# A change to a kernel

A Trainium2 kernel in Tile for eight cores. Each change is traced through the code before it is run; then its result is given, and at the end why.

## The inputs

From the reference program:

~~~python
kernel_name = 'mk_seq_preln_d1_jaxref_r8_267e6a'
~~~

The reference program's inputs, by name, type and shape, before any split over the cores:

~~~text
L0_attn_x: bfloat16 [32, 256, 128]
L0_attn_Wz: bfloat16 [128, 128]
L0_attn_bz: bfloat16 [128]
L0_attn_Wh: bfloat16 [128, 128]
L0_attn_bh: bfloat16 [128]
L0_ffn_ln_g: bfloat16 [128]
L0_ffn_ln_b: bfloat16 [128]
L0_ffn_abel_w: bfloat16 [128, 128]
L0_ffn_abel_b: bfloat16 [128]
L0_ffn_gate_w_moe: bfloat16 [128, 8]
L0_ffn_gate_b_moe: bfloat16 [8]
L0_ffn_w1: bfloat16 [8, 128, 512]
L0_ffn_b1: bfloat16 [8, 512]
L0_ffn_w2: bfloat16 [8, 512, 128]
L0_ffn_b2: bfloat16 [8, 128]
L0_ffn_gens: bfloat16 [3, 128, 128]
L0_ffn_mix_w: bfloat16 [256, 1]
L0_ffn_mix_b: bfloat16 [1]
~~~

## The kernel

This version passes the check below.

~~~python
import concourse.bass as bass
import concourse.tile as tile
from concourse import mybir
from concourse.replica_groups import get_cc_xor_peer_info
F32 = mybir.dt.float32
BF16 = mybir.dt.bfloat16
U32 = mybir.dt.uint32
AF = mybir.ActivationFunctionType
OP = mybir.AluOpType
EPS = 1e-5
NB = 4
DEG = 13
K0 = 3
C = 64
def input_shard_spec():
    return {"L0_attn_x": (("core_a", "core_b", "hbm"), None, None)}
class Plan:
    def __init__(self, slots, ready, free):
        self.ops, self.writer, self.slots = [], {}, slots
        self.ready, self.free = ready, free
    def op(self, eng, dur, fn, r=(), w=(), pr=0, alloc=None, rel=None, lat=0.0):
        deps = []
        for k in r:
            deps.append(self.writer[k] if k in self.writer else float(self.ready[k]))
        o = dict(eng=eng, dur=dur, fn=fn, deps=deps, pr=(pr, len(self.ops)), alloc=alloc, rel=rel, lat=lat)
        self.ops.append(o)
        for k in w:
            self.writer[k] = o
        return o
    def order(self):
        free = dict(self.free)
        slots = {k: [0.0] * n for k, n in self.slots.items()}
        todo, done = list(self.ops), []
        while todo:
            best = None
            cand = {}
            for o in todo:
                if "rt" not in o:
                    if any(isinstance(d, dict) and "end" not in d for d in o["deps"]):
                        continue
                    o["rt"] = max([0.0] + [d if isinstance(d, float) else
                                           d["end"] + d["lat"] + (0.06 if d["eng"] == o["eng"] else 0.11) for d in o["deps"]])
                if o["alloc"] and not slots[o["alloc"]]:
                    continue
                t = max(o["rt"], free[o["eng"]], min(slots[o["alloc"]]) if o["alloc"] else 0.0)
                cand.setdefault(o["eng"], []).append((t, o))
                if best is None or t < best:
                    best = t
            assert best is not None, "no operation can start"
            eng = next(e for e, c in cand.items() if min(t for t, _ in c) == best)
            o = min((o for t, o in cand[eng] if t <= best + 0.03), key=lambda o: o["pr"])
            t = max(best, o["rt"])
            o["start"], o["end"] = t, t + o["dur"]
            free[eng] = o["end"]
            if o["alloc"]:
                slots[o["alloc"]].remove(min(slots[o["alloc"]]))
            if o["rel"]:
                slots[o["rel"]].append(o["end"] + 0.1)
            todo.remove(o)
            done.append(o)
        return sorted(done, key=lambda o: o["start"])
def kernel(tc, ins, outs):
    nc = tc.nc
    ins = {k: v[:] for k, v in ins.items()}
    out = outs[0][:]
    x_in = ins["L0_attn_x"]
    with (
        tc.sbuf_pool(name="const", bufs=1) as cp,
        tc.sbuf_pool(name="work", bufs=2) as wp,
        tc.tile_pool(name="scratch", bufs=1, space=bass.MemoryType.DRAM) as dp,
        tc.psum_pool(name="psf", bufs=1) as psf,
        tc.psum_pool(name="psh", bufs=2) as psh,
        tc.psum_pool(name="psy", bufs=2) as psy,
        tc.manual_schedule(),
    ):
        nc.scalar.preload_act_table_set("gelu_and_others")
        xt = [cp.tile([128, 2, 128], BF16, name=f"x{b}") for b in range(NB)]
        xv = [x_in[b].rearrange("(p j) d -> p j d", j=2) for b in range(NB)]
        wzr = cp.tile([128, 128], BF16, name="wzr")
        whr = cp.tile([128, 128], BF16, name="whr")
        gens = cp.tile([128, 3, 128], BF16, name="gens")
        awg = cp.tile([128, 136], BF16, name="awg")
        bzr = cp.tile([1, 128], BF16, name="bzr")
        bias = cp.tile([128, 264], BF16, name="bias")
        rows = cp.tile([5, 128], BF16, name="rows")
        b1r = cp.tile([8, 512], BF16, name="b1r")
        hmb = cp.tile([128, 1], BF16, name="hmb")
        b2z = cp.tile([128, 2, 128], BF16, name="b2z")
        w1 = [cp.tile([128, 4, 512], BF16, name=f"w1_{q}") for q in range(2)]
        w2 = [cp.tile([128, 4, 4, 128], BF16, name=f"w2_{q}") for q in range(2)]
        ones_f = cp.tile([128, 128], F32, name="ones_f")
        ident = cp.tile([128, 128], BF16, name="ident")
        mhalf = cp.tile([128, 4], F32, name="mhalf")
        ones = cp.tile([128, 128], BF16, name="ones")
        half = cp.tile([128, 256], BF16, name="half")
        kw = [cp.tile([128, 128], BF16, name=f"kw{h}") for h in range(2)]
        umat = cp.tile([128, 128], BF16, name="umat")
        iota8 = cp.tile([128, 8], F32, name="iota8")
        iotac = cp.tile([128, C], BF16, name="iotac")
        sidx = cp.tile([128, 1], F32, name="sidx")
        bh = cp.tile([128, 264], BF16, name="bh")
        for b in range(NB):
            nc.sync.dma_start(out=xt[b][:], in_=xv[b])
        nc.scalar.dma_start(out=wzr[:], in_=ins["L0_attn_Wz"][:, :])
        nc.scalar.dma_start(out=whr[:], in_=ins["L0_attn_Wh"][:, :])
        nc.scalar.dma_start(out=gens[:], in_=ins["L0_ffn_gens"].rearrange("g i j -> i g j"))
        nc.vector.memset(ones_f[:], 1.0)
        nc.vector.memset(half[:], 0.5)
        nc.gpsimd.affine_select(out=ident[:], in_=ones_f[:], pattern=[[-1, 128]], base=0,
                                channel_multiplier=1, compare_op=OP.is_equal, fill=0.0)
        nc.vector.memset(mhalf[:], -0.5)
        nc.vector.memset(bias[:], 0.0)
        nc.gpsimd.dma_start(out=bzr[:], in_=ins["L0_attn_bz"].unsqueeze(0))
        nc.gpsimd.dma_start(out=bias[0:1, 0:128], in_=ins["L0_attn_bh"].unsqueeze(0))
        nc.sync.dma_start(out=rows[0:1, :], in_=ins["L0_ffn_ln_g"].unsqueeze(0))
        nc.sync.dma_start(out=rows[1:2, :], in_=ins["L0_ffn_ln_b"].unsqueeze(0))
        nc.sync.dma_start(out=rows[2:4, :], in_=ins["L0_ffn_mix_w"].rearrange("(a p) o -> a (p o)", a=2))
        nc.sync.dma_start(out=rows[4:5, :], in_=ins["L0_ffn_abel_b"].unsqueeze(0))
        nc.sync.dma_start(out=awg[:, 0:128], in_=ins["L0_ffn_abel_w"][:, :])
        nc.sync.dma_start(out=awg[:, 128:136], in_=ins["L0_ffn_gate_w_moe"][:, :])
        nc.sync.dma_start(out=bias[0:1, 128:256], in_=ins["L0_ffn_abel_b"].unsqueeze(0))
        nc.sync.dma_start(out=bias[0:1, 256:264], in_=ins["L0_ffn_gate_b_moe"].unsqueeze(0))
        nc.sync.dma_start(out=b1r[:], in_=ins["L0_ffn_b1"][:, :])
        for q in range(2):
            nc.sync.dma_start(out=w1[q][:], in_=ins["L0_ffn_w1"][4 * q:4 * q + 4].rearrange("e d f -> d e f"))
            nc.sync.dma_start(out=w2[q][:], in_=ins["L0_ffn_w2"][4 * q:4 * q + 4].rearrange("e (p c) d -> p e c d", c=4))
        warm = psh.tile([128, 512], F32, tag="h", name="warm")
        for i in range(12):
            nc.tensor.matmul(warm[:, 0:256], half[:, 0:128], half[:], start=True, stop=True)
        for h in range(2):
            nc.vector.memset(kw[h][:], 0.0)
        nc.vector.memset(b2z[:], 0.0)
        nc.vector.memset(ones[:], 1.0)
        for hj in range(2):
            for pr in range(2):
                r0 = 64 * hj + 32 * pr + 8
                nc.sync.dma_start(out=b2z[r0:r0 + 8, pr, :], in_=ins["L0_ffn_b2"][:, :])
        nc.sync.dma_start(out=hmb[:], in_=ins["L0_ffn_mix_b"].unsqueeze(0).to_broadcast([128, 1]))
        ready = dict(x0=2.1, x1=2.85, x2=3.55, x3=4.6, wz=2.65, wh=3.35, gens=4.5, bz=3.55, bh=4.6, rows=5.7, awg=6.4,
                     bias=7.5, b1r=8.2, w1_0=9.7, w2_0=11.3, w1_1=12.8, w2_1=14.4, b2z=15.0, hmb=15.1, ident=1.6, const=1.0)
        eng0 = dict(DVE=2.05, ACT=3.4, Pool=3.0, PE=3.2, SP=14.0)
        K = Plan(dict(t0=1, z0=1, t1=1, z1=1, h=2, y=2, hh=4), ready, eng0)
        D = {}
        V, S, G, T = nc.vector, nc.scalar, nc.gpsimd, nc.tensor
        def pe(cols, n=1):
            return (max(cols, 50) / 1.95 + 6 * n) / 1000.0
        wT = cp.tile([128, 2, 128], BF16, name="wT")
        cols = cp.tile([128, 8], F32, name="cols")
        b1c = cp.tile([128, 4, 8], F32, name="b1c")
        hmf = cp.tile([128, 1], F32, name="hmf")
        m2c = cp.tile([128, 1], BF16, name="m2c")
        NI = cp.tile([128, 129], BF16, name="NI")
        def f():
            D["wps"] = psf.tile([128, 2, 128], BF16, tag="z1", name="wps")
            T.transpose(D["wps"][:, 0, :], wzr[:], ident[:])
            T.transpose(D["wps"][:, 1, :], whr[:], ident[:])
        K.op("PE", pe(256, 2), f, r=["wz", "wh", "ident"], w=["wps"], pr=0, alloc="z1")
        K.op("ACT", 0.158, lambda: S.activation(wT[:, 0, :], D["wps"][:, 0, :], AF.Copy), r=["wps"], w=["wTa"], pr=0)
        K.op("ACT", 0.158, lambda: S.activation(wT[:, 1, :], D["wps"][:, 1, :], AF.Copy, scale=0.5), r=["wps", "wTa"], w=["wT"], pr=0, rel="z1")
        def f():
            D["bzp"] = psf.tile([128, 1], F32, tag="t1", name="bzp")
            T.matmul(D["bzp"][:], bzr[:], half[0:1, 0:1], start=True, stop=True)
        K.op("PE", 0.15, f, r=["bz"], w=["bzp"], pr=0.5, alloc="t1")
        K.op("DVE", 0.07, lambda: V.tensor_copy(out=cols[:, 5:6], in_=D["bzp"][:]), r=["bzp"], w=["hbz"], pr=0.5, rel="t1")
        def f():
            D["cps"] = psf.tile([128, 8], BF16, tag="z0", name="cps")
            T.transpose(D["cps"][:, 0:5], rows[:], ident[0:5, 0:5])
        K.op("PE", 0.15, f, r=["rows", "ident", "tpe0"] if False else ["rows", "ident"], w=["cps"], pr=2.5, alloc="z0")
        K.op("DVE", 0.07, lambda: V.tensor_copy(out=cols[:, 0:5], in_=D["cps"][:, 0:5]), r=["cps"], w=["cols"], pr=2.5, rel="z0")
        K.op("DVE", 0.07, lambda: V.tensor_copy(out=m2c[:], in_=cols[:, 3:4]), r=["cols"], w=["m2c"], pr=9)
        K.op("DVE", 0.07, lambda: V.tensor_copy(out=NI[:, 128:129], in_=cols[:, 2:3]), r=["cols"], w=["NIc"], pr=9)
        K.op("DVE", 0.07, lambda: V.tensor_scalar(out=hmf[:], in0=hmb[:], scalar1=0.5, scalar2=None, op0=OP.mult), r=["hmb"], w=["hmf"], pr=9)
        K.op("Pool", 0.26, lambda: G.tensor_scalar(out=NI[:, 0:128], in0=ident[:], scalar1=-1.0, scalar2=0.0, op0=OP.mult, op1=OP.add),
             r=["ident"], w=["NI"], pr=9)
        def f():
            G.affine_select(out=umat[:], in_=ones_f[:], pattern=[[1, 128]], base=0, channel_multiplier=-1, compare_op=OP.is_ge, fill=0.0)
            G.iota(iota8[:], [[1, 8]], base=0, channel_multiplier=0, allow_small_or_imprecise_dtypes=True)
            G.iota(iotac[:], [[1, C]], base=1, channel_multiplier=0, allow_small_or_imprecise_dtypes=True)
            G.iota(sidx[:], [[0, 1]], base=1, channel_multiplier=1, allow_small_or_imprecise_dtypes=True)
        K.op("Pool", 0.52, f, w=["iota"], pr=3)
        K.op("DVE", 0.07, lambda: V.tensor_scalar(out=sidx[C:128, :], in0=sidx[C:128, :], scalar1=-float(C), scalar2=None, op0=OP.add),
             r=["iota"], w=["sidx"], pr=9)
        def f():
            D["b1p"] = psf.tile([128, 4, 8], BF16, tag="z1", name="b1p")
            b1v = b1r[:].rearrange("e (p c) -> e c p", c=4)
            for c in range(4):
                T.transpose(D["b1p"][:, c, :], b1v[:, c, :], ident[0:8, 0:8])
        K.op("PE", 0.2, f, r=["b1r", "ident"], w=["b1p"], pr=6, alloc="z1")
        K.op("DVE", 0.1, lambda: V.tensor_copy(out=b1c[:], in_=D["b1p"][:]), r=["b1p"], w=["b1c"], pr=5, rel="z1")
        xnT = cp.tile([128, 1024], BF16, name="xnT")
        m8 = [cp.tile([128, 4, 8], F32, name=f"m8_{h}") for h in range(2)]
        ix = [cp.tile([128, 4, 8], U32, name=f"ix_{h}") for h in range(2)]
        xh, abT, base = {}, {}, {}
        def front(b, pr):
            n = lambda k: f"{k}.{b}"
            t_, z_ = f"t{b % 2}", f"z{b % 2}"
            x = xt[b]
            mk = lambda k, s, d: cp.tile(s, d, name=f"{k}{b}")
            st, mv, ve, rs = mk("st", [128, 2, 6], F32), mk("mv", [128, 2, 2], F32), mk("ve", [128, 2], F32), mk("rs", [128, 2], F32)
            xn, x1T = mk("xn", [128, 2, 128], BF16), mk("x1T", [128, 128, 2], BF16)
            th, aa, bb, hs = mk("th", [128, 256], F32), mk("aa", [128, 256], F32), mk("bb", [128, 256], F32), mk("hs", [128, 256], BF16)
            x1, st2, mv2 = mk("x1_", [128, 2, 128], F32), mk("st2_", [128, 2, 6], F32), mk("mv2_", [128, 2, 2], F32)
            v2, r2 = mk("v2_", [128, 4], F32), mk("r2_", [128, 4], F32)
            xh[b], abT[b], base[b] = mk("xh", [128, 2, 128], BF16), mk("abT", [128, 2, 128], BF16), mk("base", [128, 2, 128], F32)
            r1p, mr, bs, ab = mk("r1p", [128, 2], F32), mk("mr", [128, 2], F32), mk("bs", [128, 2, 128], F32), mk("ab", [128, 2, 128], F32)
            op = K.op
            for j in range(2):
                op("DVE", 0.202, lambda j=j: V.bn_stats(out=st[:, j, :], in_=x[:, j, :]), r=[f"x{b}"], w=[n(f"st{j}")], pr=pr)
            for j in range(2):
                op("DVE", 0.075, lambda j=j: V.bn_aggr(out=mv[:, j, :], in_=st[:, j, :]), r=[n(f"st{j}")], w=[n(f"mv{j}")], pr=pr)
            op("DVE", 0.07, lambda: V.tensor_scalar(out=ve[:], in0=mv[:, :, 1], scalar1=EPS, scalar2=None, op0=OP.add),
               r=[n("mv0"), n("mv1")], w=[n("ve")], pr=pr)
            op("Pool", 0.664, lambda: G.tensor_tensor(out=rs[:], in0=ve[:], in1=mhalf[:, 0:2], op=OP.pow), r=[n("ve")], w=[n("rs")], pr=pr)
            for j in range(2):
                op("DVE", 0.223, lambda j=j: V.tensor_scalar(out=xn[:, j, :], in0=x[:, j, :], scalar1=mv[:, j, 0:1], scalar2=rs[:, j:j + 1],
                                                             op0=OP.subtract, op1=OP.mult), r=[n("rs")], w=[n(f"xn{j}")], pr=pr)
            def f():
                D[n("tp")] = psf.tile([128, 2, 128], BF16, tag=t_, name="tp")
                for j in range(2):
                    T.transpose(D[n("tp")][:, j, :], xn[:, j, :], ident[:])
            op("PE", pe(256, 2), f, r=[n("xn0"), n("xn1"), "ident"], w=[n("tp")], pr=pr, alloc=t_)
            op("ACT", 0.264, lambda: S.activation(x1T[:].rearrange("d p j -> d j p"), D[n("tp")][:], AF.Copy), r=[n("tp")], w=[n("x1T")], pr=pr, rel=t_)
            rhs = x1T[:].rearrange("d p j -> d (p j)")
            def f():
                D[n("zh")] = psf.tile([128, 2, 256], F32, tag=z_, name="zh")
                T.matmul(D[n("zh")][:, 0, :], wT[:, 0, :], rhs, start=True, stop=True)
            op("PE", pe(256), f, r=[n("x1T"), "wT"], w=[n("zh0")], pr=pr, alloc=z_)
            def f():
                T.matmul(D[n("zh")][:, 1, :], wT[:, 1, :], rhs, start=True, stop=False)
                T.matmul(D[n("zh")][:, 1, :], bias[:, 0:128], half[:], start=False, stop=True)
            op("PE", pe(512, 2), f, r=[n("zh0"), "bh"], w=[n("zh1")], pr=pr)
            op("ACT", 0.358, lambda: S.activation(th[:], D[n("zh")][:, 0, :], AF.Tanh, bias=cols[:, 5:6], scale=0.5),
               r=[n("zh0"), "hbz", n("zh1")], w=[n("th")], pr=pr)
            op("Pool", 0.363, lambda: G.tensor_scalar(out=aa[:], in0=th[:], scalar1=-0.5, scalar2=0.5 + 1e-8, op0=OP.mult, op1=OP.add),
               r=[n("th")], w=[n("aa")], pr=pr)
            op("DVE", 0.335, lambda: V.scalar_tensor_tensor(out=bb[:], in0=th[:], scalar=1.0, in1=D[n("zh")][:, 1, :], op0=OP.add, op1=OP.mult),
               r=[n("th"), n("zh1")], w=[n("bb")], pr=pr, rel=z_)
            op("DVE", 0.582, lambda: V.tensor_tensor_scan(out=hs[:], data0=aa[:], data1=bb[:], initial=0.0, op0=OP.mult, op1=OP.add),
               r=[n("aa"), n("bb")], w=[n("hs")], pr=pr)
            hv = hs[:].rearrange("e (p j) -> e j p", j=2)
            def f():
                D[n("hp")] = psf.tile([128, 2, 128], F32, tag=t_, name="hp")
                for j in range(2):
                    T.matmul(D[n("hp")][:, j, :], ident[:], x[:, j, :], start=True, stop=False)
                    T.matmul(D[n("hp")][:, j, :], hv[:, j, :], ident[:], start=False, stop=True)
            op("PE", pe(512, 4), f, r=[n("hs")], w=[n("hp")], pr=pr, alloc=t_)
            for j in range(2):
                op("DVE", 0.202, lambda j=j: V.bn_stats(out=st2[:, j, :], in_=D[n("hp")][:, j, :]), r=[n("hp")], w=[n(f"st2{j}")], pr=pr)
            op("ACT", 0.264, lambda: S.activation(x1[:], D[n("hp")][:], AF.Copy), r=[n("hp"), n("st20"), n("st21")], w=[n("x1")], pr=pr, rel=t_)
            for j in range(2):
                op("DVE", 0.075, lambda j=j: V.bn_aggr(out=mv2[:, j, :], in_=st2[:, j, :]), r=[n(f"st2{j}")], w=[n(f"mv2{j}")], pr=pr)
            def f():
                V.tensor_scalar(out=v2[:, 0:2], in0=mv2[:, :, 1], scalar1=1.0 + EPS, scalar2=EPS * EPS, op0=OP.mult, op1=OP.add)
                V.tensor_scalar(out=v2[:, 2:4], in0=mv2[:, :, 1], scalar1=EPS, scalar2=None, op0=OP.add)
            op("DVE", 0.14, f, r=[n("mv20"), n("mv21")], w=[n("v2")], pr=pr)
            op("Pool", 0.983, lambda: G.tensor_tensor(out=r2[:], in0=v2[:], in1=mhalf[:], op=OP.pow), r=[n("v2")], w=[n("r2")], pr=pr)
            for j in range(2):
                op("DVE", 0.256, lambda j=j: V.tensor_scalar(out=xh[b][:, j, :], in0=x1[:, j, :], scalar1=mv2[:, j, 0:1], scalar2=r2[:, j:j + 1],
                                                             op0=OP.subtract, op1=OP.mult), r=[n("r2"), n("x1")], w=[n(f"xh{j}")], pr=pr)
            def f():
                D[n("tp2")] = psf.tile([128, 256], BF16, tag=t_, name="tp2")
                for j in range(2):
                    T.transpose(D[n("tp2")][:, j * 128:(j + 1) * 128], xh[b][:, j, :], ident[:])
            op("PE", pe(256, 2), f, r=[n("xh0"), n("xh1")], w=[n("tp2")], pr=pr, alloc=t_)
            nT = xnT[:, b * 256:(b + 1) * 256]
            op("DVE", 0.319, lambda: V.tensor_scalar(out=nT, in0=D[n("tp2")][:], scalar1=cols[:, 0:1], scalar2=cols[:, 1:2], op0=OP.mult, op1=OP.add),
               r=[n("tp2"), "cols"], w=[n("xnT")], pr=pr, rel=t_)
            def f():
                D[n("ag")] = psf.tile([128, 2, 136], F32, tag=t_, name="ag")
                for j in range(2):
                    T.matmul(D[n("ag")][:, j, :], xnT[:, b * 256 + j * 128: b * 256 + (j + 1) * 128], awg[:], start=True, stop=False)
                    T.matmul(D[n("ag")][:, j, :], ones[:], bias[:, 128:264], start=False, stop=True)
            op("PE", pe(544, 4), f, r=[n("xnT"), "awg", "bias"], w=[n("ag")], pr=pr, alloc=t_)
            def f():
                D[n("at")] = psf.tile([128, 256], F32, tag=z_, name="at")
                T.matmul(D[n("at")][:], awg[:, 0:128], nT, start=True, stop=True)
            op("PE", pe(256), f, r=[n("xnT"), "awg"], w=[n("at")], pr=pr + 0.2, alloc=z_)
            h, q = b // 2, 2 * (b % 2)
            def f():
                for j in range(2):
                    V.max(out=m8[h][:, q + j, :], in_=D[n("ag")][:, j, 128:136])
                for j in range(2):
                    V.max_index(out=ix[h][:, q + j, :], in_max=m8[h][:, q + j, :], in_values=D[n("ag")][:, j, 128:136])
            op("DVE", 0.36, f, r=[n("ag")], w=[n("ix")], pr=pr)
            op("ACT", 0.264, lambda: S.activation(ab[:], D[n("ag")][:, :, 0:128], AF.Gelu), r=[n("ag"), n("ix")], w=[n("ab")], pr=pr + 0.3, rel=t_)
            op("ACT", 0.358, lambda: S.activation(abT[b][:].rearrange("p j d -> p (j d)"), D[n("at")][:], AF.Gelu, bias=cols[:, 4:5]),
               r=[n("at")], w=[n("abT")], pr=pr + 0.3, rel=z_)
            def f():
                G.tensor_scalar(out=r1p[:], in0=r2[:, 2:4], scalar1=1.0, scalar2=1.0, op0=OP.mult, op1=OP.add)
                G.tensor_tensor(out=mr[:], in0=mv2[:, :, 0], in1=r2[:, 2:4], op=OP.mult)
                G.tensor_scalar(out=mr[:], in0=mr[:], scalar1=-1.0, scalar2=0.0, op0=OP.mult, op1=OP.add)
            op("Pool", 0.3, f, r=[n("r2")], w=[n("mr")], pr=pr + 5)
            for j in range(2):
                op("Pool", 0.421, lambda j=j: G.tensor_scalar(out=bs[:, j, :], in0=x1[:, j, :], scalar1=r1p[:, j:j + 1], scalar2=mr[:, j:j + 1],
                                                              op0=OP.mult, op1=OP.add), r=[n("mr"), n("x1")], w=[n(f"bs{j}")], pr=pr + 5)
            op("Pool", 0.679, lambda: G.tensor_tensor(out=base[b][:], in0=bs[:], in1=ab[:], op=OP.add), r=[n("ab"), n("bs0"), n("bs1")], w=[n("base")], pr=pr + 5)
        kd = [dp.tile([128, 128], BF16, name=f"kd{h}") for h in range(2)]
        kb = [cp.tile([128, 2, 1024], BF16, name=f"kb{h}") for h in range(2)]
        keyv = [kw[h][:].rearrange("p (j b q) -> p b j q", j=2, b=2) for h in range(2)]
        kT = [cp.tile([128, 128], BF16, name=f"kT{h}") for h in range(2)]
        def route(h, pr):
            n = lambda k: f"{k}.h{h}"
            mkt = lambda k, s, d: cp.tile(s, d, name=f"{k}h{h}")
            ixf, oh, mk = mkt("ixf", [128, 4, 2], F32), mkt("oh", [128, 4, 2, 8], F32), mkt("mk", [128, 4, 8], BF16)
            dl, tw, ww, ow = mkt("dl", [128, 4], F32), mkt("tw", [128, 4], F32), mkt("ww", [128, 4, 2], F32), mkt("ow", [128, 4, 2, 8], F32)
            op = K.op
            ixs = [f"ix.{2 * h}", f"ix.{2 * h + 1}"]
            op("DVE", 0.075, lambda: V.tensor_copy(out=ixf[:], in_=ix[h][:, :, 0:2]), r=ixs, w=[n("ixf")], pr=pr)
            op("DVE", 0.075, lambda: V.tensor_tensor(out=dl[:], in0=m8[h][:, :, 0], in1=m8[h][:, :, 1], op=OP.subtract), r=ixs, w=[n("dl")], pr=pr)
            op("ACT", 0.097, lambda: S.activation(tw[:], dl[:], AF.Tanh, scale=0.5), r=[n("dl")], w=[n("tw")], pr=pr)
            op("DVE", 0.135, lambda: V.tensor_tensor(out=oh[:], in0=iota8[:].unsqueeze(1).unsqueeze(1).to_broadcast([128, 4, 2, 8]),
                                                     in1=ixf[:].unsqueeze(3).to_broadcast([128, 4, 2, 8]), op=OP.is_equal), r=[n("ixf"), "iota"], w=[n("oh")], pr=pr)
            op("DVE", 0.102, lambda: V.tensor_tensor(out=mk[:], in0=oh[:, :, 0, :], in1=oh[:, :, 1, :], op=OP.add), r=[n("oh")], w=[n("mk")], pr=pr)
            def f():
                D[n("cum")] = psf.tile([128, 4, 8], F32, tag="t0", name="cum")
                T.matmul(D[n("cum")][:].rearrange("p a e -> p (a e)"), umat[:], mk[:].rearrange("p a e -> p (a e)"), start=True, stop=True)
            op("PE", 0.05, f, r=[n("mk"), "iota"], w=[n("cum")], pr=pr, alloc="t0")
            def f():
                V.tensor_scalar(out=ww[:, :, 0], in0=tw[:], scalar1=0.5, scalar2=0.5, op0=OP.mult, op1=OP.add)
                V.tensor_scalar(out=ww[:, :, 1], in0=tw[:], scalar1=-0.5, scalar2=0.5, op0=OP.mult, op1=OP.add)
            op("DVE", 0.142, f, r=[n("tw")], w=[n("ww")], pr=pr + 0.1)
            op("DVE", 0.102, lambda: V.tensor_tensor(out=keyv[h][:, :, :, 0:8], in0=D[n("cum")][:].rearrange("p (b j) e -> p b j e", b=2),
                                                     in1=mk[:].rearrange("p (b j) e -> p b j e", b=2), op=OP.mult), r=[n("cum")], w=[n("key")], pr=pr, rel="t0")
            op("DVE", 0.135, lambda: V.tensor_tensor(out=ow[:], in0=oh[:], in1=ww[:].unsqueeze(3).to_broadcast([128, 4, 2, 8]), op=OP.mult),
               r=[n("ww")], w=[n("ow")], pr=pr + 0.1)
            owv = ow[:].rearrange("p (b j) k e -> p b j k e", b=2)
            op("DVE", 0.102, lambda: V.tensor_tensor(out=keyv[h][:, :, :, 8:16], in0=owv[:, :, :, 0, :], in1=owv[:, :, :, 1, :], op=OP.add),
               r=[n("ow"), n("key")], w=[n("wk")], pr=pr + 0.1)
            def f():
                D[n("kp")] = psf.tile([128, 128], BF16, tag="t1", name="kp")
                T.transpose(D[n("kp")][:], kw[h][:], ident[:])
            op("PE", pe(128), f, r=[n("wk")], w=[n("kp")], pr=pr + 0.2, alloc="t1")
            op("ACT", 0.158, lambda: S.activation(kT[h][:], D[n("kp")][:], AF.Copy), r=[n("kp")], w=[n("kT")], pr=pr + 0.2, rel="t1")
            op("SP", 0.6, lambda: nc.sync.dma_start(out=kd[h][:, :], in_=kT[h][:]), r=[n("kT")], w=[n("kd")], pr=pr, lat=2.0)
            def f():
                for j in range(2):
                    src = kd[h][64 * j:64 * j + 64, :].rearrange("(b q) t -> b q t", b=2)[:, 0:8, :].rearrange("b q t -> b (q t)")
                    nc.sync.dma_start(out=kb[h][64 * j:64 * j + 64], in_=src.unsqueeze(0).to_broadcast([64, 2, 1024]))
            op("SP", 1.2, f, r=[n("kd")], w=[n("kb")], pr=pr, lat=3.0)
        mT = [cp.tile([128, 2, 2, 128], BF16, name=f"mT{h}") for h in range(2)]
        xga = cp.tile([128, 8, 2, 4, C], BF16, name="xga")
        wsl = cp.tile([128, 8, 4], F32, name="wsl")
        ysb = cp.tile([128, 8, 4, 128], BF16, name="ysb")
        def gather(h, pr, act, pool):
            n = lambda k: f"{k}.h{h}"
            D[n("P")] = cp.tile([128, 4, 8, C], BF16, name=f"P{h}")
            P = D[n("P")]
            xg = xga[:, :, h]
            for a in range(4):
                b, j = 2 * h + a // 2, a % 2
                gt = f"z{a % 2}" if h else "h"
                i0 = iotac[:].unsqueeze(1).to_broadcast([128, 8, C])
                i1 = keyv[h][:, a // 2, j, 0:8].unsqueeze(2).to_broadcast([128, 8, C])
                if a in pool:
                    K.op("Pool", 1.15, lambda a=a, i0=i0, i1=i1: G.tensor_tensor(out=P[:, a], in0=i0, in1=i1, op=OP.subtract), r=[n("key")], w=[n(f"Pd{a}")], pr=pr)
                    K.op("DVE", 0.2, lambda a=a: V.tensor_scalar(out=P[:, a].rearrange("p e s -> p (e s)"), in0=P[:, a].rearrange("p e s -> p (e s)"), scalar1=0.0,
                                                                 scalar2=None, op0=OP.is_equal), r=[n(f"Pd{a}")], w=[n(f"P{a}")], pr=pr)
                else:
                    K.op("DVE", 0.602, lambda a=a, i0=i0, i1=i1: V.tensor_tensor(out=P[:, a], in0=i0, in1=i1, op=OP.is_equal), r=[n("key")], w=[n(f"P{a}")], pr=pr)
                def f(a=a, b=b, j=j, gt=gt):
                    D[n(f"gp{a}")] = (psf if h else psh).tile([128, 8, C], F32, tag=gt, name="gp")
                    T.matmul(D[n(f"gp{a}")][:].rearrange("p e s -> p (e s)"), xh[b][:, j, :], P[:, a].rearrange("p e s -> p (e s)"), start=True, stop=True)
                K.op("PE", pe(512), f, r=[n(f"P{a}"), f"xh{j}.{b}"], w=[n(f"gp{a}")], pr=pr, alloc=gt)
                if a in act:
                    K.op("ACT", 0.664, lambda a=a: S.activation(xg[:, :, a, :], D[n(f"gp{a}")][:], AF.Identity, scale=cols[:, 0:1], bias=cols[:, 1:2]),
                         r=[n(f"gp{a}"), "cols"], w=[n(f"xg{a}")], pr=pr, rel=gt)
                else:
                    K.op("DVE", 0.719, lambda a=a: V.tensor_scalar(out=xg[:, :, a, :], in0=D[n(f"gp{a}")][:], scalar1=cols[:, 0:1], scalar2=cols[:, 1:2],
                                                                   op0=OP.mult, op1=OP.add), r=[n(f"gp{a}"), "cols"], w=[n(f"xg{a}")], pr=pr, rel=gt)
            def f():
                D[n("wsp")] = psy.tile([128, 8, 2], F32, tag="y", name="wsp")
                for a in range(4):
                    b, j = a // 2, a % 2
                    for e in range(8):
                        T.matmul(D[n("wsp")][64 * j:64 * j + 64, e, b:b + 1], P[:, a, e, :], keyv[h][:, b, j, 8 + e:9 + e], start=True, stop=True)
            K.op("PE", 1.0, f, r=[n(f"P{a}") for a in range(4)] + [n("wk")], w=[n("wsp")], pr=pr + 0.6, alloc="y")
            K.op("DVE", 0.081, lambda: V.tensor_copy(out=wsl[:, :, 2 * h:2 * h + 2], in_=D[n("wsp")][:]), r=[n("wsp")], w=[n("wsl")], pr=pr + 0.6, rel="y")
        def expert(e, hs, pr):
            n = lambda k: f"{k}.{e}.{hs[0]}"
            nh = len(hs)
            xgs = [f"xg{a}.h{h}" for a in range(4) for h in hs]
            w1v = w1[e // 4][:, e % 4, :].rearrange("d (p c) -> d c p", c=4)
            rhs = xga[:, e, hs[0]:hs[0] + nh].rearrange("p h a s -> p (h a s)")
            w = 256 * nh
            per = 2 // nh
            pairs = [2 * h + b for h in hs for b in range(2)]
            p0 = pairs[0]
            for c0 in range(0, 4, per):
                def f(c0=c0):
                    if c0 == 0:
                        D[n("hh")] = wp.tile([128, 4, 512], BF16, tag="hh", bufs=4, name="hh")
                    hp = D[n(f"hp{c0}")] = psh.tile([128, 512], F32, tag="h", name="hps")
                    for c in range(per):
                        T.matmul(hp[:, c * w:(c + 1) * w], w1v[:, c0 + c, :], rhs, start=True, stop=True)
                K.op("PE", pe(512, per), f, r=xgs + [f"w1_{e // 4}"], w=[n(f"hp{c0}")], pr=pr, alloc="h")
                for c in range(per):
                    K.op("ACT", 0.358 if nh == 1 else 0.571,
                         lambda c=c, c0=c0: S.activation(D[n("hh")][:, c0 + c, 0:w], D[n(f"hp{c0}")][:, c * w:(c + 1) * w], AF.Gelu, bias=b1c[:, c0 + c, e:e + 1]),
                         r=[n(f"hp{c0}"), "b1c"], w=[n(f"hh{c0 + c}")], pr=pr, rel="h" if c == per - 1 else None)
            for i, p in enumerate(pairs):
                def f(i=i, p=p):
                    if i == 0:
                        D[n("yp")] = psy.tile([128, 4, 128], F32, tag="y", name="yp")
                    for c in range(4):
                        T.matmul(D[n("yp")][:, i, :], D[n("hh")][:, c, i * 128:(i + 1) * 128], w2[e // 4][:, e % 4, c, :], start=(c == 0), stop=(c == 3))
                K.op("PE", pe(512, 4), f, r=[n(f"hh{c}") for c in range(4)] + [f"w2_{e // 4}"] + ([n(f"yp{i - 1}")] if i else []),
                     w=[n(f"yp{i}")], pr=pr + 0.015, alloc="y" if i == 0 else None)
            m = len(pairs)
            K.op("DVE", 0.07 + 0.133 * m, lambda: V.tensor_tensor(out=ysb[:, e, p0:p0 + m, :], in0=D[n("yp")][:, 0:m, :],
                                                                  in1=wsl[:, e, p0:p0 + m].unsqueeze(2).to_broadcast([128, m, 128]), op=OP.mult),
                 r=[n(f"yp{m - 1}")] + [f"wsl.h{h}" for h in hs], w=[f"ysb{e}.h{h}" for h in hs], pr=pr, rel="y")
        pt = [cp.tile([128, 2, 8, 128], BF16, name=f"pt{h}") for h in range(2)]
        def scatter(h, order, pr):
            n = lambda k: f"{k}.h{h}"
            tg = ("t0", "t1") if h == 0 else ("z0", "z1")
            K.op("DVE", 0.663, lambda: V.tensor_scalar(out=pt[h][:].rearrange("p b e t -> p (b e t)"), in0=kb[h][:].rearrange("p b f -> p (b f)"), scalar1=sidx[:], scalar2=None,
                                                       op0=OP.is_equal), r=[n("kb"), "sidx"], w=[n("pt")], pr=pr)
            def f():
                D[n("sp")] = [psf.tile([128, 4, 128], F32, tag=tg[0], name="sp0"), None]
            K.op("PE", 0.001, f, r=[f"ysb{order[0]}.h{h}", n("pt"), "b2z", "kT.h0", "kT.h1"] + [f"xg{a}.h1" for a in range(4)], w=[n("spa")], pr=pr, alloc=tg[0])
            def f():
                D[n("sp")][1] = psf.tile([128, 4, 128], F32, tag=tg[1], name="sp1")
                sp = D[n("sp")]
                for b in range(2):
                    for j in range(2):
                        r = slice(64 * j, 64 * j + 64)
                        T.matmul(sp[j][:, b, :], b2z[r, b, :], kT[h][r, :], start=(b == 0), stop=False)
            K.op("PE", 0.3, f, r=[n("spa")], w=[n("s-1")], pr=pr + 0.02, alloc=tg[1])
            for i, e in enumerate(order):
                def f(e=e, i=i):
                    sp = D[n("sp")]
                    for b in range(2):
                        for j in range(2):
                            r = slice(64 * j, 64 * j + 64)
                            T.matmul(sp[j][:, b, :], ysb[r, e, 2 * h + b, :], pt[h][r, b, e, :], start=False, stop=(i == 7 and b == 1))
                K.op("PE", 0.25, f, r=[f"ysb{e}.h{h}", n(f"s{i - 1}")], w=[n(f"s{i}")], pr=pr + 0.03)
            K.op("ACT", 0.264, lambda: S.activation(mT[h][:, 0], D[n("sp")][0][:, 0:2, :], AF.Copy), r=[n("s7")], w=[n("mT0")], pr=pr - 0.1, rel=tg[0])
            K.op("DVE", 0.331, lambda: V.tensor_copy(out=mT[h][:, 1], in_=D[n("sp")][1][:, 0:2, :]), r=[n("s7")], w=[n("mT1")], pr=pr - 0.1, rel=tg[1])
        A0 = cp.tile([128, 128], BF16, name="A0")
        AT = cp.tile([128, 2, 128], BF16, name="AT")
        Hs = [cp.tile([128, 3, 128], BF16, name=f"H{i}") for i in range(2)]
        PT = cp.tile([128, 128], BF16, name="PT")
        R = cp.tile([128, 129], BF16, name="R")
        RT = cp.tile([128, 128], BF16, name="RT")
        def rotation(pr):
            op = K.op
            def f():
                D["gT"] = psy.tile([128, 3, 128], BF16, tag="y", name="gT")
                for g in range(3):
                    T.transpose(D["gT"][:, g, :], gens[:, g, :], ident[:])
            op("PE", pe(384, 3), f, r=["gens", "ident"], w=["gT"], pr=pr, alloc="y")
            op("ACT", 0.158, lambda: S.activation(A0[:], D["gT"][:, 0, :], AF.Copy), r=["gT"], w=["A0"], pr=pr)
            op("ACT", 0.158, lambda: S.activation(Hs[0][:, 0, :], D["gT"][:, 0, :], AF.Copy, scale=1.0 / DEG), r=["gT"], w=["Ha"], pr=pr)
            op("ACT", 0.264, lambda: S.activation(AT[:], D["gT"][:, 1:3, :], AF.Copy), r=["gT"], w=["AT"], pr=pr, rel="y")
            op("ACT", 0.264, lambda: S.activation(Hs[0][:, 1:3, :], gens[:, 1:3, :], AF.Copy, scale=1.0 / DEG), r=["Ha", "AT", "A0"], w=["H"], pr=pr)
            cur = 0
            for k in range(DEG - 1, 0, -1):
                for g in range(3):
                    def f(g=g, cur=cur, k=k):
                        if g == 0:
                            D["eps"] = psy.tile([128, 3, 128], F32, tag="y", name="eps")
                        T.matmul(D["eps"][:, g, :], gens[:, 0, :] if g == 0 else AT[:, g - 1, :], Hs[cur][:, g, :], start=True, stop=False)
                        T.matmul(D["eps"][:, g, :], ident[:], A0[:] if g == 0 else gens[:, g, :], start=False, stop=k > 1)
                        if k == 1:
                            T.matmul(D["eps"][:, g, :], ident[:], ident[:], start=False, stop=True)
                    op("PE", pe(256, 2), f, r=["H"], w=[f"eps{g}"], pr=pr, alloc="y" if g == 0 else None)
                cur = 1 - cur
                op("ACT", 0.371, lambda cur=cur, k=k: S.activation(Hs[cur][:], D["eps"][:], AF.Copy, scale=1.0 / k),
                   r=["eps0", "eps1", "eps2"], w=["H"], pr=pr, rel="y")
            X = Hs[cur]
            def f():
                D["pt_"] = psy.tile([128, 128], F32, tag="y", name="pt_")
                T.matmul(D["pt_"][:], X[:, 1, :], X[:, 0, :], start=True, stop=True)
            op("PE", pe(128), f, r=["H"], w=["pt_"], pr=pr, alloc="y")
            op("ACT", 0.158, lambda: S.activation(PT[:], D["pt_"][:], AF.Copy), r=["pt_"], w=["PT"], pr=pr, rel="y")
            def f():
                D["rp"] = psy.tile([128, 2, 128], F32, tag="y", name="rp")
                T.matmul(D["rp"][:, 0, :], PT[:], X[:, 2, :], start=True, stop=True)
                T.matmul(D["rp"][:, 1, :], X[:, 2, :], PT[:], start=True, stop=True)
            op("PE", pe(256, 2), f, r=["PT"], w=["rp"], pr=pr, alloc="y")
            op("ACT", 0.158, lambda: S.activation(R[:, 0:128], D["rp"][:, 0, :], AF.Copy), r=["rp"], w=["Ra"], pr=pr)
            op("ACT", 0.158, lambda: S.activation(RT[:], D["rp"][:, 1, :], AF.Copy), r=["rp"], w=["RT"], pr=pr, rel="y")
            def f():
                D["rm"] = psy.tile([128, 1], F32, tag="y", name="rm")
                T.matmul(D["rm"][:], RT[:], m2c[:], start=True, stop=True)
            op("PE", 0.05, f, r=["RT", "m2c"], w=["rm"], pr=pr, alloc="y")
            op("ACT", 0.06, lambda: S.activation(R[:, 128:129], D["rm"][:], AF.Copy), r=["rm", "Ra"], w=["R"], pr=pr, rel="y")
        every = [cp.tile([128, 8, 2, 128], BF16, name=f"every{b}") for b in range(NB)]
        mine = [cp.tile([128, 2, 128], BF16, name=f"mine{b}") for b in range(NB)]
        def tail(b, pr):
            n = lambda k: f"{k}.{b}"
            h, z_ = b // 2, f"z{b % 2}"
            t, g = cp.tile([128, 2], F32, name=f"t{b}"), cp.tile([128, 2], F32, name=f"g{b}")
            def f():
                nz = D[n("nz")] = psy.tile([128, 2, 129], F32, tag="y", name="nz")
                for j in range(2):
                    T.matmul(nz[:, j, :], mT[h][:, j, b % 2, :], R[:], start=True, stop=False)
                    T.matmul(nz[:, j, :], abT[b][:, j, :], NI[:], start=False, stop=True)
            K.op("PE", pe(516, 4), f, r=[f"mT0.h{h}", f"mT1.h{h}", "R", "NI", "NIc", n("abT")], w=[n("nz")], pr=pr, alloc="y")
            K.op("ACT", 0.146, lambda: S.activation(t[:], D[n("nz")][:, :, 128], AF.Tanh, bias=hmf[:], scale=0.5), r=[n("nz"), "hmf"], w=[n("t")], pr=pr)
            K.op("DVE", 0.07, lambda: V.tensor_scalar(out=g[:], in0=t[:], scalar1=0.5, scalar2=0.5, op0=OP.mult, op1=OP.add), r=[n("t")], w=[n("g")], pr=pr)
            for j in range(2):
                K.op("DVE", 0.263, lambda j=j: V.scalar_tensor_tensor(out=mine[b][:, j, :], in0=D[n("nz")][:, j, 0:128], scalar=g[:, j:j + 1],
                                                                      in1=base[b][:, j, :], op0=OP.mult, op1=OP.add),
                     r=[n("g"), n("base")], w=[n(f"mine{j}")], pr=pr, rel="y" if j else None)
        out_v = out.rearrange("(r b) (p j) d -> b p r (j d)", r=8, j=2)
        def send(cc, bs):
            for arm in tc.SwitchCoreId([mybir.EngineType.Pool, mybir.EngineType.SP], n=128):
                r = arm.logical % 8
                if r:
                    peer = get_cc_xor_peer_info(arm.logical, r, node_id_4=arm.node_id_4)
                    for b in bs:
                        cc.remote_dma(every[b][:, r], mine[b][:], remote_sem=cc.sems[b], pid=peer.peer_pid,
                                      routing_id=peer.peer_routing_id, dma_engine_mask=peer.peer_dma_mask)
                else:
                    total = sum(bin(get_cc_xor_peer_info(arm.logical + q, q, node_id_4=arm.node_id_4).peer_dma_mask).count("1")
                                for q in range(1, 8))
                    if bs[0] == 0:
                        cc.wait_entry_barrier(synchronizes=[every[0][:]])
                    for b in bs:
                        nc.sync.dma_start(out=out_v[b][:, 0], in_=mine[b][:].rearrange("p j d -> p (j d)"))
                    for b in bs:
                        cc.wait_inc(cc.sems[b], total, acquire=[every[b][:]])
                        nc.sync.dma_start(out=out_v[b][:, 1:8], in_=every[b][:, 1:8].rearrange("p r j d -> p r (j d)"))
        front(0, 0)
        front(1, 1)
        route(0, 1.1)
        rotation(2.9)
        front(2, 3)
        front(3, 3.2)
        gather(0, 2, (0, 1, 3), (3,))
        route(1, 3.5)
        gather(1, 4, (), (0, 1, 2, 3))
        seq = [(e, [0]) for e in range(K0)] + [(e, [0, 1]) for e in range(K0, 8)] + [(e, [1]) for e in range(K0)]
        for i, (e, hs) in enumerate(seq):
            expert(e, hs, 6 + 0.01 * i)
        scatter(0, list(range(8)), 6.5)
        tail(0, 5.5)
        tail(1, 5.6)
        scatter(1, list(range(K0, 8)) + list(range(K0)), 6.6)
        tail(2, 7)
        tail(3, 7.1)
        K.op("Pool", 0.1, lambda: send(D["cc"], [0, 1]), r=[f"mine{j}.{b}" for j in range(2) for b in range(2)], pr=9)
        K.op("Pool", 0.1, lambda: send(D["cc"], [2, 3]), r=[f"mine{j}.{b}" for j in range(2) for b in range(2, 4)], pr=9)
        ops = K.order()
        at = min(i for i, o in enumerate(ops) if o["pr"][0] == 5.5)
        for o in ops[:at]:
            o["fn"]()
        with tc.collective(replica_groups=[list(range(8))], shared_outs=[e[:] for e in every], sems=NB) as cc:
            D["cc"] = cc
            for o in ops[at:]:
                o["fn"]()
        print("PLAN", max(o["end"] for o in ops), {e: round(sum(o["dur"] for o in ops if o["eng"] == e), 1) for e in eng0})
~~~

## The check

Each version is built for the chip and then run in the instruction-level simulator with its race detector on. The run must end, and the outputs must be finite and agree with the reference within bounds. A version can fail by a data race, a semaphore race, a deadlock, NaN or inf, wrong values, a read of memory that it has not written, or a refusal by the build. The simulator fills memory that was never written with NaN and refuses most reads of bytes that still belong to an earlier tile. Tile gives a tile its slot at its first write; tiles of one tag take their slots in the order in which the code first writes them, while other ready work may be reordered; a deadlock over slots is found when the kernel is built. The race detector takes semaphore waits and drains, with what follows from them, as order. Queue order serves between TensorE's matmuls and transposes, except in the row-tile case below; on another engine it does not order a compute instruction's write after an earlier compute instruction's read, whatever the distance. It also counts as data races, when nothing orders them, two engines on one PSUM bank and 32-partition quadrant, reads included; two matmuls from different row tiles of one tiling mode into one bank and quadrant; and two Pool instructions in which different Q7 cores both read or both write the same 16 partitions, the cores being counted from each operand's start partition. A wait on an engine's compute instruction covers its earlier compute instructions. Most reads of SBUF or PSUM bytes last written under another tensor's name are refused, padding included.

## Change 1, to the kernel above

~~~diff
--- before.py
+++ after.py
@@ -10,7 +10,6 @@
 EPS = 1e-5
 NB = 4
 DEG = 13
-K0 = 3
 C = 64
 def input_shard_spec():
     return {"L0_attn_x": (("core_a", "core_b", "hbm"), None, None)}
@@ -417,7 +416,7 @@
                                                        op0=OP.is_equal), r=[n("kb"), "sidx"], w=[n("pt")], pr=pr)
             def f():
                 D[n("sp")] = [psf.tile([128, 4, 128], F32, tag=tg[0], name="sp0"), None]
-            K.op("PE", 0.001, f, r=[f"ysb{order[0]}.h{h}", n("pt"), "b2z", "kT.h0", "kT.h1"] + [f"xg{a}.h1" for a in range(4)], w=[n("spa")], pr=pr, alloc=tg[0])
+            K.op("PE", 0.001, f, r=[f"ysb{e}.h{h}" for e in order[0]] + [n("pt"), "b2z", "kT.h0", "kT.h1"] + [f"xg{a}.h1" for a in range(4)], w=[n("spa")], pr=pr, alloc=tg[0])
             def f():
                 D[n("sp")][1] = psf.tile([128, 4, 128], F32, tag=tg[1], name="sp1")
                 sp = D[n("sp")]
@@ -426,16 +425,17 @@
                         r = slice(64 * j, 64 * j + 64)
                         T.matmul(sp[j][:, b, :], b2z[r, b, :], kT[h][r, :], start=(b == 0), stop=False)
             K.op("PE", 0.3, f, r=[n("spa")], w=[n("s-1")], pr=pr + 0.02, alloc=tg[1])
-            for i, e in enumerate(order):
-                def f(e=e, i=i):
+            for i, es in enumerate(order):
+                def f(es=es):
                     sp = D[n("sp")]
-                    for b in range(2):
-                        for j in range(2):
-                            r = slice(64 * j, 64 * j + 64)
-                            T.matmul(sp[j][:, b, :], ysb[r, e, 2 * h + b, :], pt[h][r, b, e, :], start=False, stop=(i == 7 and b == 1))
-                K.op("PE", 0.25, f, r=[f"ysb{e}.h{h}", n(f"s{i - 1}")], w=[n(f"s{i}")], pr=pr + 0.03)
-            K.op("ACT", 0.264, lambda: S.activation(mT[h][:, 0], D[n("sp")][0][:, 0:2, :], AF.Copy), r=[n("s7")], w=[n("mT0")], pr=pr - 0.1, rel=tg[0])
-            K.op("DVE", 0.331, lambda: V.tensor_copy(out=mT[h][:, 1], in_=D[n("sp")][1][:, 0:2, :]), r=[n("s7")], w=[n("mT1")], pr=pr - 0.1, rel=tg[1])
+                    for e in es:
+                        for b in range(2):
+                            for j in range(2):
+                                r = slice(64 * j, 64 * j + 64)
+                                T.matmul(sp[j][:, b, :], ysb[r, e, 2 * h + b, :], pt[h][r, b, e, :], start=False, stop=(e == 7 and b == 1))
+                K.op("PE", 0.1 + 0.14 * len(es), f, r=[f"ysb{e}.h{h}" for e in es] + [n(f"s{i - 1}")], w=[n(f"s{i}")], pr=pr - 0.1)
+            K.op("ACT", 0.264, lambda: S.activation(mT[h][:, 0], D[n("sp")][0][:, 0:2, :], AF.Copy), r=[n("s1")], w=[n("mT0")], pr=pr - 0.1, rel=tg[0])
+            K.op("DVE", 0.331, lambda: V.tensor_copy(out=mT[h][:, 1], in_=D[n("sp")][1][:, 0:2, :]), r=[n("s1")], w=[n("mT1")], pr=pr - 0.1, rel=tg[1])
         A0 = cp.tile([128, 128], BF16, name="A0")
         AT = cp.tile([128, 2, 128], BF16, name="AT")
         Hs = [cp.tile([128, 3, 128], BF16, name=f"H{i}") for i in range(2)]
@@ -525,23 +525,28 @@
         front(0, 0)
         front(1, 1)
         route(0, 1.1)
-        rotation(2.9)
+        rotation(5)
         front(2, 3)
         front(3, 3.2)
         gather(0, 2, (0, 1, 3), (3,))
         route(1, 3.5)
         gather(1, 4, (), (0, 1, 2, 3))
-        seq = [(e, [0]) for e in range(K0)] + [(e, [0, 1]) for e in range(K0, 8)] + [(e, [1]) for e in range(K0)]
-        for i, (e, hs) in enumerate(seq):
-            expert(e, hs, 6 + 0.01 * i)
-        scatter(0, list(range(8)), 6.5)
+        for e in range(8):
+            expert(e, [0], 6 + 0.01 * e)
+            expert(e, [1], 8 + 0.01 * e)
+        scatter(0, (range(0, 7), range(7, 8)), 6.5)
         tail(0, 5.5)
         tail(1, 5.6)
-        scatter(1, list(range(K0, 8)) + list(range(K0)), 6.6)
+        scatter(1, (range(0, 7), range(7, 8)), 8.5)
         tail(2, 7)
         tail(3, 7.1)
         K.op("Pool", 0.1, lambda: send(D["cc"], [0, 1]), r=[f"mine{j}.{b}" for j in range(2) for b in range(2)], pr=9)
         K.op("Pool", 0.1, lambda: send(D["cc"], [2, 3]), r=[f"mine{j}.{b}" for j in range(2) for b in range(2, 4)], pr=9)
+        def filler():
+            T.matmul(psh.tile([128, 256], F32, tag="h", name="warm2")[:], half[:, 0:128], half[:], start=True, stop=True)
+        for i in range(30):
+            K.ready[f"fill{i}"] = 4.5 + 0.9 * i
+            K.op("PE", pe(256), filler, r=[f"fill{i}"], pr=50, alloc="h", rel="h")
         ops = K.order()
         at = min(i for i, o in enumerate(ops) if o["pr"][0] == 5.5)
         for o in ops[:at]:
~~~

### Trace

1. The diff in order.
   - `K0 = 3` is deleted.
   - In `scatter`, `spa` now reads `ysb{e}.h{h}` for all `e in order[0]`. It still takes tag t0 or z0.
   - The scatter loop now runs over two groups, `range(0, 7)` and `range(7, 8)`. The matmuls into `sp[j]` keep their indices, `stop` tests `e == 7`, and `mT0`/`mT1` read `s1`.
   - `rotation` moves from priority 2.9 to 5 (tag y of `psy`, 2 slots).
   - The expert sequence becomes 16 half experts, `[0]` at 6+ and `[1]` at 8+ (tags h, hh, y).
   - `scatter(1, ...)` moves to 8.5.
   - 30 `filler` matmuls go into fresh `psh` tiles of tag h.

2. Do the names resolve? `K0` was used in `seq` and in the second `scatter` call; both are replaced, and no other printed line reads it. `order[0]` is a range, so the list comprehension works. Group i=0 reads `s-1`, written by the 0.3 op; group i=1 reads `s0` and writes `s1`, which both copies read. `es` is bound as a default, and `h` and `n` belong to the call. `K.ready[f"fill{i}"]` is set before `K.op` looks it up. All names resolve.

3. The scatter accumulation, h=0. `sp0` and `sp1` are `[128, 4, 128]` F32, 2048 bytes each, so one bank each. The opening op runs `start=(b == 0)`: for j=0, b=0 clears the bits of the bank of `sp[0]` and writes columns 0–127; b=1 with start False finds clear bits and overwrites columns 128–255. That matches the Trainium skill's PSUM page, where a first matmul clears the whole bank and a later one overwrites where the bit is clear. Then e=0..6 add (28 matmuls), and e=7 adds with `stop` at b=1. Every expert is added exactly once for each b and j. For h=1 the order was 3..7,0..2 and is now 0..7; only rounding order moves.

4. Could two row tiles meet in one bank? Rows `64*j:64*j+64` go only to `sp[j]`, and `sp[0]`, `sp[1]` are separate tiles with separate tags. Joining experts into one op does not alter that pairing. The copies read `sp[0]` on ACT and `sp[1]` on DVE, different banks, after the matmuls.

5. Are the `ysb` bytes written before they are read? `expert(e, [0])` has `p0 = 0`, m=2 and writes `ysb[:, e, 0:2, :]`; `expert(e, [1])` has `p0 = 2` and writes `ysb[:, e, 2:4, :]`. Scatter reads `2 * h + b`, so 0,1 and 2,3. All 16 are declared before either scatter, so `self.writer` holds each key, and group 1 waits on `ysb7`. The Python order follows planned starts, and a start is never before a dependency's end.

6. A half expert by hand: `nh=1`, `w=256`, `per=2`. For c0=0, two matmuls fill columns 0–255 and 256–511 of one h bank; for c0=2 the same in another bank. ACT writes `hh[:, c, 0:256]` for c=0..3. The yp matmuls read `i * 128:(i + 1) * 128` for i=0,1, that is 0–255. Columns 256–511 of `hh` stay unwritten and unread. For `[1]`, `rhs` is `xga[:, e, 1:2]`, written by the four `xg{a}.h1` ops in `xgs`. Keys end in `.e.0` or `.e.1`, so they do not collide. The operands are defined.

7. The `hh` tag has four slots, but no op names it as `alloc`, so the planner does not guard it. Can expert n's first gelu be emitted before expert n−4's yp? A half expert costs 4 × 0.358 = 1.43 us of ACT. Its yp costs two PE ops of about 0.28 us at `pr + 0.015`, ahead of the first stage of the expert two later. Falling four behind needs yp to lack a y slot for long, which means `ysb` ops (0.336 us on DVE) starved for several experts.

8. DVE load around then: gather(0) at priority 2 precedes the h0 experts because they need `xg{a}.h0`. Remaining are fronts 2 and 3, whose chains pause for Pool `pow` of 0.66 and 0.98 us, then gather(1), whose four subtracts on Pool take 1.15 us each while DVE spends 0.2 + 0.719 per column group. That leaves about 0.23 us idle per 1.15, and the planner starts any ready `ysb` in such a gap. A `ysb` about every 1.25 us keeps up with one expert per 1.43 us of ACT. The lag should stay below four. An exact plan is not computed here, so a small risk remains.

9. Tag y with two slots. Could two yp tiles hold both while waiting on `wsl`, whose `wsp` also needs y? `wsp` needs P and `wk`, ready before the xg columns that experts need, and its priority 2.6 or 4.6 beats 6 and 8. When a slot frees, both have the same t and the lower priority value wins. Rotation at 5 holds one y tile at a time, each released by an ACT copy that depends on no other y tile. The release of `nz` by the `mine` ops waits for `base`, which depends on Pool and `ab`, not y. No cycle.

10. Does rotation's later priority break its slot ends? `gT` is released by the AT copy, and A0 and Ha have the same ready time and earlier indices, so they precede it. `rp` likewise: Ra before RT. `R` is only read by `nz`, which lists it.

11. Tags t and z. `scatter(0)` waits on `kT.h1` and `xg{a}.h1`, hence after route(1), whose key follows the `ix` of both fronts. The `ag` tiles in t0/t1 are released by gelu copies that need no scatter. `scatter(1)` takes z0/z1 after gather(1) freed them. Postponing `spa` until seven `ysb` exist only takes the slots later.

12. The filler: out `[128, 256]` F32 is 1 KiB in one bank, `half[:, 0:128]` and `half[:]` are BF16 and set to 0.5, with start and stop both set. It has legal operands. The tile has no reader, as `warm` has none; its only access is the matmul. `alloc="h", rel="h"` take and return one planned slot. A neighbour such as `hps` overwriting the bank is TensorE after TensorE, and the skill's PSUM page says matmuls start and complete in program order. If the earlier tile in the slot was read by ACT, the planner puts that read before the filler and Tile adds the wait. `psh` still has two banks; the total is 4+2+2=8.

13. A planner nuance: a chosen op starts at `max(best, o["rt"])`, up to 0.03 before its slot's time. A release is posted at end + 0.1, so the accessor still sorts first. Fillers do not upset this.

14. The split at priority 5.5: `at` looks for exactly 5.5. The new values 5, 6.4, 8.4, 8.5, 8.0x and 50 miss it, so `tail(0)` still sets it. `send` reads `D["cc"]` after the `mine` ops of the tails, inside the context. Its waits and increments are untouched, and fillers and experts inside the context touch neither `every` nor `mine`.

15. Weighing: no wrong index, no unwritten read and no new bank sharing was found. The only open item is the unplanned four-slot `hh` ring with 16 tiles, a possible build deadlock but against the DVE rates of step 8. The riskiest new access is the filler's write into tag h, closed by `alloc="h", rel="h"`, in-order TensorE writes and the wait that Tile adds for the earlier tile's reads. The forecast is a pass.

Verdict before the run: it passes the check (chance of passing: 83 in 100).

### Result

The version passed the check.

## Why change 1 passed

A near version deadlocked:

~~~text
concourse.bass_interp.DeadlockException: Deadlock detected!
Tile hps_818 (needed by I-819, InstMatmult from kernel.py::393) is waiting for a slot of tag 'h' of pool 'psh' (bufs=2); all of that tag's slots are held by hps_813, warm_171.
If the tiles on a line above must be live at the same time, raise bufs= for their tag or give some of them another tag.
Core 0, ins I-820, InstMatmult from kernel.py::393 deadlocked waiting for instruction I-819, InstMatmult from kernel.py::393 to start in instruction I-820
Core 0, ins I-827, InstMatmult from kernel.py::404 deadlocked waiting for instruction I-820, InstMatmult from kernel.py::393 to start in instruction I-827
[cut]
~~~

From that version to this one:

~~~diff
--- before.py
+++ after.py
@@ -543,7 +543,9 @@
         K.op("Pool", 0.1, lambda: send(D["cc"], [0, 1]), r=[f"mine{j}.{b}" for j in range(2) for b in range(2)], pr=9)
         K.op("Pool", 0.1, lambda: send(D["cc"], [2, 3]), r=[f"mine{j}.{b}" for j in range(2) for b in range(2, 4)], pr=9)
+        def filler():
+            T.matmul(psh.tile([128, 256], F32, tag="h", name="warm2")[:], half[:, 0:128], half[:], start=True, stop=True)
         for i in range(30):
             K.ready[f"fill{i}"] = 4.5 + 0.9 * i
-            K.op("PE", pe(256), lambda: T.matmul(warm[:, 0:256], half[:, 0:128], half[:], start=True, stop=True), r=[f"fill{i}"], pr=50)
+            K.op("PE", pe(256), filler, r=[f"fill{i}"], pr=50, alloc="h", rel="h")
         ops = K.order()
         at = min(i for i, o in enumerate(ops) if o["pr"][0] == 5.5)
~~~

The place most likely to break was tag `h` of `psh`, which has `bufs=2` and is shared by `warm`, the `gp` tiles of `gather(0)`, the `hps` tiles of the experts and the 30 new matmuls. A tile keeps its slot until its last access. In the passing version each filler writes a tile of its own, `psh.tile([128, 256], F32, tag="h", name="warm2")`, and is planned with `alloc="h", rel="h"`. Its only access is that matmul, so the slot is free once it is done, and `warm` ends with the twelve early matmuls.

The near version instead wrote `warm[:, 0:256]` in every filler, with planned ready times up to 4.5 + 0.9 × 29 = 30.6. That kept the early tile live among the experts, and the planner, given no `alloc`, did not count it. The message shows this: the slots are "held by hps_813, warm_171" while hps_818 waits. The printed lines show I-820 and I-827 waiting behind I-819; likely a later matmul into `warm` sat behind them on TensorE, so the slot could not come back, though the cut message does not print that link.

The rule, from the message and the code: with two slots, a tile rewritten late holds one until that late write.

On a chip. No chip run of this version is shown, and a pass in the simulator leaves that open.

The trace in hindsight. The forecast was right. Step 12 decided it: the filler's tile has one access and its slot is planned. It did not spell out that this also ends `warm` early. One step is incomplete. Step 8 lists the remaining DVE work as fronts 2 and 3 and then gather(1); it leaves out the DVE ops of `route(1)` and the `pt` op of 0.663 us in `scatter(0)`. For `gather(1, 4, (), (0, 1, 2, 3))` its 0.2, 0.719 and 0.23 are right; one `ysb` op of 0.336 us per column group exceeds that gap and stretches the period to 0.2 + 0.719 + 0.336, the 1.25 us that the step gives. Step 13 is true: it states that an op may start up to 0.03 before its slot's time, and with the release posted at end + 0.1 a margin of at least 0.07 remains. Steps 7 and 8 rest on estimates; the result settles the `hh` doubt for this build.

To carry over. When filler matmuls are added to a kernel with a two-slot PSUM tag, check which tile each one writes: rewriting an early tile late holds its slot to that point, while a fresh tile planned with its slot's allocation and release does not.
